# Routing one more row's quarter of the softmax block through the DMA transpose, and rebalancing the opening row normalisation between Pool and ScalarE

A Trainium2 kernel in raw Bass, reviewed for correctness before it was run.

## The reference

~~~python
import numpy as np
import jax
import jax.numpy as jnp
def _softmax(x, axis=-1):
    return jax.nn.softmax(x, axis=axis)
def _gelu(x):
    return jax.nn.gelu(x, approximate=True)
def _silu(x):
    return jax.nn.silu(x)
def _sigmoid(x):
    return jax.nn.sigmoid(x)
def _layernorm(x, axis=-1, eps=1e-05):
    m = jnp.mean(x, axis=axis, keepdims=True)
    v = jnp.var(x, axis=axis, keepdims=True)
    return (x - m) / jnp.sqrt(v + eps)
def _scatter_add(tgt, idx, src, axis=0):
    return tgt.at[idx].add(src)
def _segment_sum(src, seg, n):
    return jax.ops.segment_sum(src, seg, n)
kernel_name = 'mk_adj_resnorm_d2_adj_r2_a21315'
def setup_inputs(seed: int=0):
    np.random.seed(seed)
    _w = jnp.asarray
    def _rec_inputs():
        import jax
        import jax.numpy as jnp
        _gk = jax.random.key(seed)
        x = -0.000929 + 1 * jax.random.normal(jax.random.fold_in(_gk, 1), (4096, 128), jnp.float32)
        _a = jax.random.bernoulli(jax.random.fold_in(_gk, 2), 0.000976562, (4096, 4096))
        _af = _a.astype(jnp.float32)
        adj = _af
        return (x, adj)
    x, adj = _rec_inputs()
    def _L0_gnn_setup():
        import jax, jax.numpy as jnp
        import numpy as np
        N, D = (4096, 128)
        EDGE_PROB = 0.005
        COS_EPS = 1e-08
        key = jax.random.key(seed)
        kx, ka = jax.random.split(key)
        x = jax.random.normal(kx, (N, D), dtype=jnp.float32)
        adj = (jax.random.uniform(ka, (N, N)) < EDGE_PROB).astype(jnp.float32)
        return {'t': jnp.float32(0.0), 'x': x, 'adj': adj, 'alpha': jnp.float32(0.5), 'beta': jnp.float32(1.0)}
    _L0_gnn_all = _L0_gnn_setup()
    _L0_gnn_in = {k: v for k, v in _L0_gnn_all.items() if k in ('t', 'alpha', 'beta')}
    del _L0_gnn_all
    def _L1_gnn_setup():
        import jax, jax.numpy as jnp
        import numpy as np
        N = 8192
        IN_DIM = 128
        OUT_DIM = 128
        key = jax.random.key(seed)
        k1, k2, k3 = jax.random.split(key, 3)
        X = jax.random.normal(k1, (N, IN_DIM), dtype=jnp.float32)
        adjm = jax.random.uniform(k2, (N, N), dtype=jnp.float32)
        stdv = float(np.sqrt(2.0 / (IN_DIM + OUT_DIM)))
        weights = jax.random.uniform(k3, (IN_DIM, OUT_DIM), dtype=jnp.float32, minval=-stdv, maxval=stdv)
        return {'X': X, 'adjm': adjm, 'weights': weights}
    _L1_gnn_all = _L1_gnn_setup()
    _L1_gnn_in = {k: v for k, v in _L1_gnn_all.items() if k in ('weights',)}
    del _L1_gnn_all
    return {'x': x, 'adj': adj, 'L0_gnn_t': _L0_gnn_in['t'], 'L0_gnn_alpha': _L0_gnn_in['alpha'], 'L0_gnn_beta': _L0_gnn_in['beta'], 'L1_gnn_weights': _L1_gnn_in['weights']}
def reference(x, adj, L0_gnn_t, L0_gnn_alpha, L0_gnn_beta, L1_gnn_weights):
    import jax
    import jax.numpy as jnp
    def _L0_gnn_ref(t, x, adj, alpha, beta):
        import jax, jax.numpy as jnp
        import numpy as np
        N, D = (4096, 128)
        EDGE_PROB = 0.005
        COS_EPS = 1e-08
        deg = jnp.clip(adj.sum(axis=1), 1.0)
        dis = deg ** (-0.5)
        adj_norm = dis[:, None] * adj * dis[None, :]
        diffusion = adj_norm @ x - x
        norms = jnp.maximum(jnp.linalg.norm(x, axis=-1), COS_EPS)
        sim = x @ x.T / (norms[:, None] * norms[None, :])
        attn = jax.nn.softmax(beta * sim * adj, axis=1)
        attn = jax.lax.stop_gradient(attn)
        return diffusion + jax.nn.sigmoid(alpha) * (attn @ x - x)
    def _L1_gnn_ref(X, adjm, weights):
        import jax, jax.numpy as jnp
        import numpy as np
        N = 8192
        IN_DIM = 128
        OUT_DIM = 128
        XW = jnp.matmul(X, weights)
        Y = jnp.matmul(adjm, XW)
        return jax.nn.relu(Y)
    x = _layernorm(x + _L0_gnn_ref(L0_gnn_t, x, adj, L0_gnn_alpha, L0_gnn_beta), axis=-1)
    x = _layernorm(x + _L1_gnn_ref(x, adj, L1_gnn_weights), axis=-1)
    return x
_drawn_inputs = setup_inputs
def setup_inputs(seed=0):
    import zlib
    import numpy as np
    out = dict(_drawn_inputs(seed))
    spreads = {}
    factors = {}
    for name, (base, spread) in spreads.items():
        noise = np.random.default_rng([zlib.crc32(name.encode()), seed]).standard_normal(out[name].shape)
        drawn = base * np.exp(spread * noise) if base else spread * noise
        out[name] = jnp.asarray(drawn.astype(out[name].dtype))
    for name, factor in factors.items():
        out[name] = (out[name] * factor).astype(out[name].dtype)
    return out
~~~

## The kernel before

This version passed the check below.

Parts that the change does not touch are left out, as marked.

~~~python
from contextlib import ExitStack
import concourse.bass as bass
from concourse import mybir
ALU = mybir.AluOpType
ACT = mybir.ActivationFunctionType
AX = mybir.AxisListType
F32 = mybir.dt.float32
F16 = mybir.dt.float16
F8 = mybir.dt.float8e4
U8 = mybir.dt.uint8
U16 = mybir.dt.uint16
U32 = mybir.dt.uint32
I32 = mybir.dt.int32
P = 128
K = 2
BANK = 512
BYTE_TOP = (128, 8)
BYTE_F8_BITS = 0x40404040
BYTE_F8 = 2.0
XN_SCALE = 64.0
E_SCALE = 4096.0
X_SCALE = 4096.0
X1_SCALE = 256.0
LN_EPS = 1e-5
MIN_NORM = 1e-8
LOWEST = -3.0e38
def two_layer_gnn(nc, x, adj, alpha, beta, weights, out):
    N, D = x.shape
    R = N // P
    G = 4
    B = R // K
    Q = R // G
    CH = 1024
    C = N // CH
    TC = CH // P
    H = N // BANK
    TH = BANK // P
    LAG = 3
    TB = 4
    EXP_ORDER = (2, 3, 0, 1)
    ATTEND_ORDER = (0, 4, 1, 5, 2, 6, 3, 7)
    SLOT = (0, 2, 1, 3)
    FIRST_EXP = (0, 2, 3, 1)
    LAST_EXP = (0, 2, 3, 1)
    LAST_ATTEND = (0, 1, 4, 5, 6, 7, 2, 3)
    LATE_ATTEND = (0, 4, 5, 1, 2, 6, 7, 3)
    W = CH // 4
    assert D == P and C == 4 and H == 8 and R == 32 and Q == 8
    with ExitStack() as ctx:
        def sb(name, shape, dt):
            return ctx.enter_context(nc.sbuf_tensor(name, shape, dt))
        def psum(name, shape, dt):
            return ctx.enter_context(nc.psum_tensor(name, shape, dt))
        def sem(name):
            return ctx.enter_context(nc.semaphore(name))
# ... lines 56 to 106 left out
        norms2_done = sem("norms2_done")
        root_done = sem("root_done")
        floor_set = sem("floor_set")
        dve_step = sem("dve_step")
        rnorm_done = sem("rnorm_done")
        xn_done = [sem(f"xn_done{q}") for q in range(C)]
        xnt_turned = sem("xnt_turned")
        xnt_hi = sem("xnt_hi")
        xnt_lo = sem("xnt_lo")
        sign_done = sem("sign_done")
        signed = sem("signed")
        top_done = sem("top_done")
        great_done = sem("great_done")
# ... lines 120 to 139 left out
        e_hi = sem("e_hi")
        e_lo = sem("e_lo")
        ex_hi = sem("ex_hi")
        ex_lo = sem("ex_lo")
        ex_turned = [sem(f"ex_turned{n}") for n in range(2)]
        third_hi = sem("third_hi")
        third_lo = sem("third_lo")
        third_turned = sem("third_turned")
        attn_part = sem("attn_part")
        u_half = sem("u_half")
        attn_read = sem("attn_read")
        total_done = sem("total_done")
        deg_step = sem("deg_step")
# ... lines 153 to 187 left out
        ones = eT_parts[0:1, 1, 1, 0:2 * P].bitcast(F32)
        mean = [mv[:, n, 0:1] for n in range(G)]
        var = [mv[:, n, 1:2] for n in range(G)]
        words = [adj_bytes[:, q, :].bitcast(U32).rearrange("p (i w) -> p i w", i=C) for q in range(2)]
        spare = land[:, 0, :, :].rearrange("p i j -> p (i j)").bitcast(F16)
        third = spare[:, 0:2 * CH].rearrange("p (a j) -> p a j", a=2)
        thirdT = spare[:, 2 * CH:4 * CH].rearrange("p (t i) -> p t i", i=P)
        packed_half = [packed[:, m, :].bitcast(U16) for m in range(2)]
        stages = [land[:, 0, :, :].bitcast(U32), stage[:, :, :]]
        quads8 = [a.bitcast(F8).rearrange("p n (b i k) -> p b k n i", b=B, k=K) for a in stages]
        stage8 = [stage[:, n, :].bitcast(F8).rearrange("p (b i k) -> p b i k", b=B, k=K) for n in range(G)]
        def score_bank(h, start):
            return ps_e[:, h - 2 if h < 4 else h - 4, :] if start and h % 4 >= 2 else ps_s[:, h % 2, :]
        block = ctx.enter_context(nc.Block())
        @block.sync
        def _(sp):
            for q in range(C):
                sp.dma_start(x_b[:, 4 * q:4 * q + 4, :], x_v[:, 4 * q:4 * q + 4, :]).then_inc(x_loaded[q], 16)
            def land_piece(b, k, i):
                sp.dma_start(land[:, k % 2, i, :],
                             adj_v[b, k // K, k % K, :, i * CH:(i + 1) * CH]).then_inc(land_full[k % 2][i], 16)
            def turn_adj(m, q):
                sp.wait_ge(packed_done, 2 * m + 2)
                sp.dma_start_transpose(packT[:, bass.ds(m * W, W)].bitcast(U16).rearrange("p (a i) -> p a i", i=P),
                                       packed_half[q]).wait_op(x_loaded[0], 16, "sem-ge").then_inc(adj_turned, 16)
            def turn_ex(r, q, n):
                sp.wait_ge(ex_lo, 2 * r + (n + 1))
                sp.dma_start_transpose(eTx[:, q, n, :, :],
                                       e_parts[:, n, :, :].rearrange("p a j -> p (a j)")).wait_op(
                                           x_loaded[0], 16, "sem-ge").then_inc(ex_turned[n], 16)
            sp.dma_start(beta_c, beta.rearrange("(a o) -> a o", o=1).to_broadcast([P, 1])).then_inc(small_loaded, 16)
            sp.dma_start(alpha_c, alpha.rearrange("(a o) -> a o", o=1).to_broadcast([P, 1])).then_inc(small_loaded, 16)
            for k in range(G):
                for i in range(C):
                    if k >= 2:
                        sp.wait_ge(cast_done, (k - 2) * C + i + 1)
                    land_piece(0, k, i)
                    if k == G - 1 and i == 2:
# ... lines 226 to 229 left out
            def turn(b, k):
                r, q = b * G + (k - (G - 1)), 1 - k % 2
                turn_ex(r, q, 1)
                for i in range(C):
                    sp.wait_ge(cast_done, b * (G * C) + ((k - 2) * C + i + 1))
                    land_piece(b, k, i)
                if q == 0:
                    turn_adj(b * 2 + (k // 2 - 1), 1 - k // 2)
                turn_ex(r + 1, 1 - q, 0)
            for k in range(G):
                turn(1, k)
            with sp.Fori(2, Q) as b:
                for k in range(G):
                    turn(b, k)
            turn_ex(R - 3, 1, 1)
            turn_ex(R - 2, 0, 0)
            turn_ex(R - 2, 0, 1)
            turn_adj(R // 2 - 1, 1)
            turn_ex(R - 1, 1, 0)
            turn_ex(R - 1, 1, 1)
            sp.wait_ge(third_lo, 1)
            sp.dma_start_transpose(thirdT, third.rearrange("p a j -> p (a j)")).wait_op(
                x_loaded[0], 16, "sem-ge").then_inc(third_turned, 16)
            sp.wait_ge(e_turned, R * TB - 2)
            sp.wait_ge(ex_lo, 2 * R)
            sp.dma_start(wts, weights).then_inc(w_loaded, 16)
            with sp.Fori(0, Q - 1) as g:
                sp.wait_ge(out_done, g * G + G)
                sp.dma_start(out_v[g], u_b[:, bass.ds(g * 2, 2), :]).then_inc(out_stored, 16)
            for b in range(2):
                sp.wait_ge(out_done, R - 2 + 2 * b)
                sp.dma_start(out_v[Q - 1, :, b, :], u_b[:, B - 2 + b, :]).then_inc(out_stored, 16)
            sp.wait_ge(out_stored, 16 * (Q + 1))
        @block.gpsimd
        def _(pool):
            nc.gpsimd.memset(ones, 1.0)
            nc.gpsimd.memset(ident[:, :], 0.0).then_inc(ident_zero, 1)
            pool.wait_ge(ident_zero, 1)
            nc.gpsimd.affine_select(out=ident[:, :], in_=ident[:, :], compare_op=ALU.not_equal, fill=1.0, base=0,
                                    pattern=[[-1, P]], channel_multiplier=1).then_inc(ident_done, 1)
            def unit_rows(q):
                pool.wait_ge(rnorm_done, q + 1)
                nc.gpsimd.tensor_tensor(
                    early[:, q * CH:(q + 1) * CH].rearrange("p (r d) -> p r d", d=D), x_keep[:, q * TC:(q + 1) * TC, :],
                    norm_r[:, q * TC:(q + 1) * TC].unsqueeze(2).to_broadcast([P, TC, D]),
                    ALU.mult).then_inc(xn_done[q], 1)
            def sign_block(r, q, j, first=False):
                if not first:
                    pool.wait_ge(s_done, r * H - H)
                nc.gpsimd.tensor_tensor(xn_signed[:, q, :, :], xn_parts[:, :, bass.ds(r * P + (SLOT[j] - j) * P, P)],
                                        sign_beta.unsqueeze(2).to_broadcast([P, 2, P]), ALU.mult).then_inc(signed, 1)
            def pack(r, q, m, s, first=False):
                pool.wait_ge(cast_done, r * C + C)
                if q == 0:
                    if not first:
                        pool.wait_ge(adj_turned, m * 16 - 16)
                    nc.gpsimd.tensor_tensor(packed[:, s, :], words[q][:, 0, :], words[q][:, 1, :],
                                            ALU.add).then_inc(pack_step, 1)
                    pool.wait_ge(pack_step, m * 5 + 1)
                    nc.gpsimd.tensor_tensor(packed[:, s, :], packed[:, s, :], words[q][:, 2, :],
                                            ALU.add).then_inc(pack_step, 1)
                    pool.wait_ge(pack_step, m * 5 + 2)
                else:
                    pool.wait_ge(packed_done, r)
                    for i in range(C - 1):
                        nc.gpsimd.tensor_tensor(packed[:, s, :], packed[:, s, :], words[q][:, i, :],
                                                ALU.add).then_inc(pack_step, 1)
                        pool.wait_ge(pack_step, m * 5 + (3 + i))
                nc.gpsimd.tensor_tensor(packed[:, s, :], packed[:, s, :], words[q][:, 3, :],
                                        ALU.add).then_inc(packed_done, 1)
            def ex_high(r, q, n, first=False, place=0):
                pool.wait_ge(exp_done, r * C + (n + 1 + place))
                if not first:
                    pool.wait_ge(ex_turned[n], r * 16)
                nc.gpsimd.tensor_scalar(e_parts[:, n, 0, :], scores[:, q, (n + 2) * CH:(n + 3) * CH], E_SCALE, 1.0,
                                        ALU.mult, ALU.mult).wait_op(sign_done, 1, "sem-ge").then_inc(ex_hi, 1)
# ... lines 306 to 341 left out
            sign_block(3, 1, 3)
            pool.wait_ge(sigma_done, 1)
            minus_x(0)
            pack(2, 0, 1, 1, first=True)
# ... lines 346 to 366 left out
            sign_block(R - 2, 0, 2)
            pack(R - 3, 1, R // 2 - 2, 0)
            ex_high(R - 3, 1, 0)
            ex_high(R - 3, 1, 1)
            sign_block(R - 1, 1, 3)
            pack(R - 2, 0, R // 2 - 1, 1)
            pool.wait_ge(cast_done, C * R)
            pool.wait_ge(deg_step, 2 * C)
            deg_q = deg[:, :, :].rearrange("p c (m q) -> p c m q", q=2)
            nc.gpsimd.tensor_tensor(deg_q, deg_q, deg_unit[:, :, :].unsqueeze(2).to_broadcast([P, C, R // 2, 2]),
                                    ALU.mult).then_inc(deg_step, 1)
            pool.wait_ge(deg_step, 2 * C + 1)
            nc.gpsimd.tensor_tensor(deg[:, 0:2, :], deg[:, 0:2, :], deg[:, 2:4, :], ALU.add).then_inc(deg_step, 1)
            pool.wait_ge(deg_step, 2 * C + 2)
            nc.gpsimd.tensor_tensor(dis[:, :], deg[:, 0, :], deg[:, 1, :], ALU.add).then_inc(deg_step, 1)
            pool.wait_ge(deg_step, 2 * C + 3)
            nc.gpsimd.tensor_scalar(dis[:, :], dis[:, :], 1.0, 1.0, ALU.mult, ALU.max).then_inc(deg_done, 1)
            ex_high(R - 2, 0, 0)
            ex_high(R - 2, 0, 1)
            pack(R - 1, 1, R // 2 - 1, 1)
            pool.wait_ge(dis_done, 1)
            def y_rows(q):
                y_q = x_keep[:, q * TC:(q + 1) * TC, :]
                nc.gpsimd.tensor_tensor(y_q, y_q, norm_r[:, q * TC:(q + 1) * TC].unsqueeze(2).to_broadcast([P, TC, D]),
                                        ALU.mult).then_inc(y_done, 1)
            y_rows(0)
            y_rows(1)
            y_rows(2)
            ex_high(R - 1, 1, 0, place=1)
            ex_high(R - 1, 1, 1, place=1)
            pool.wait_ge(exp_done, R * C)
            pool.wait_ge(cast_done, R * C)
            nc.gpsimd.tensor_scalar(third[:, 0, :], scores[:, 1, CH:2 * CH], E_SCALE, 1.0,
                                    ALU.mult, ALU.mult).wait_op(sign_done, 1, "sem-ge").then_inc(third_hi, 1)
        @block.scalar
        def _(act):
            def squares(q):
                act.wait_ge(x_loaded[q], 16)
                nc.scalar.activation(early[:, q * CH:(q + 1) * CH],
                                     x_keep[:, q * TC:(q + 1) * TC, :].rearrange("p r d -> p (r d)"),
                                     ACT.Square).then_inc(squares_done, 1)
            def block_squares(q, a):
                if a == 0:
                    act.wait_ge(floor_set, 1)
                    act.wait_ge(x_loaded[q], 16)
                for r in range(q * TC + a * TC // 2, q * TC + (a + 1) * TC // 2):
                    ins = nc.scalar.activation(early[:, r * P:(r + 1) * P], x_keep[:, r, :], ACT.Square,
                                               accum_out=norm2[:, r, 0:1])
                if a == 1:
                    ins.then_inc(squares_done, 1)
            def norm_root(q):
                act.wait_ge(norms2_done, q + 1)
                nc.scalar.activation(norm[:, q * TC:(q + 1) * TC], norm[:, q * TC:(q + 1) * TC], ACT.Sqrt,
                                     scale=1.0 / (XN_SCALE * XN_SCALE)).then_inc(root_done, 1)
            def cast(r, q, i, first=False):
                if not first:
                    act.wait_ge(packed_done, r - 1)
                act.wait_ge(land_full[q][i], r * 8 + (16 - 8 * q))
                nc.scalar.activation(adj_bytes[:, q, i * CH:(i + 1) * CH], land[:, q, i, :], ACT.Copy,
                                     scale=float(BYTE_TOP[q] >> i), accum_out=deg[:, i, bass.ds(r, 1)]).then_inc(cast_done, 1)
            act.wait_ge(eps_set, 1)
            nc.scalar.activation(table_loads[0], eps_c, ACT.Sqrt)
            def turned_high(g):
                act.wait_ge(xnt_turned, g + 1)
                nc.scalar.activation(xn_parts[:, 0, g * BANK:(g + 1) * BANK], ps_e[:, g % 4, :],
                                     ACT.Copy).then_inc(xnt_hi, 1)
            squares(0)
            squares(1)
# ... lines 435 to 439 left out
            norm_root(2)
            block_squares(3, 1)
            turned_high(1)
            norm_root(3)
            turned_high(2)
            turned_high(3)
            cast(0, 0, 0, first=True)
            turned_high(4)
            turned_high(5)
            turned_high(6)
            turned_high(7)
            cast(0, 0, 1, first=True)
            nc.scalar.activation(table_loads[0], eps_c, ACT.Exp)
            cast(0, 0, 2, first=True)
            cast(0, 0, 3, first=True)
            cast(1, 1, 0, first=True)
            cast(1, 1, 1, first=True)
            def exps(r, q, i, order=EXP_ORDER):
                if i == order[0]:
                    act.wait_ge(max_done, r + 1)
                piece = scores[:, q, i * CH:(i + 1) * CH]
                nc.scalar.activation(piece, piece, ACT.Exp, bias=neg_max[q], scale=abs_beta,
                                     accum_out=csum[:, q, i:i + 1]).then_inc(exp_done, 1)
            def e_high(r, b, first=False, order=ATTEND_ORDER):
                act.wait_ge(e_turned, r * TB + (b + 1))
                if not first:
                    act.wait_ge(attn_part, r * H + (order.index(b) + 1 - H))
                nc.scalar.activation(eT_parts[:, b, 0, :], ps_e[:, b % 2, :], ACT.Copy,
                                     scale=E_SCALE).then_inc(e_hi, 1)
            def row(r, q, order=ATTEND_ORDER):
                for h in range(H):
                    if h % 2 == 0:
                        e_high(r, h // 2, order=order)
                    if h < C:
                        cast(r + 2, q, h)
                    else:
                        exps(r + 1, 1 - q, EXP_ORDER[h - C])
            exps(0, 0, 0, FIRST_EXP)
# ... lines 478 to 485 left out
            e_high(0, 3, first=True)
            act.wait_ge(small_loaded, 32)
            nc.scalar.activation(e_alpha, alpha_c, ACT.Exp, scale=-1.0).then_inc(alpha_exp, 1)
            cast(2, 0, 0)
            cast(2, 0, 1)
            cast(2, 0, 2)
            exps(1, 1, 2)
            exps(1, 1, 3)
            exps(1, 1, 0)
            exps(1, 1, 1)
            cast(2, 0, 3)
            row(1, 1, order=range(H))
            with act.Fori(2, R - 3, 2) as r:
                row(r, 0)
                row(r + 1, 1)
            def y_high(q):
                act.wait_ge(y_done, q + 1)
                nc.scalar.activation(y_parts[:, q * TC:(q + 1) * TC, 0, :], x_keep[:, q * TC:(q + 1) * TC, :],
                                     ACT.Copy).then_inc(y_hi, 1)
            e_high(R - 2, 0)
            e_high(R - 2, 1)
            act.wait_ge(deg_done, 1)
            nc.scalar.activation(dis[:, :], dis[:, :], ACT.Sqrt).then_inc(deg_root, 1)
            nc.scalar.activation(table_loads[1], eps_c, ACT.Exp)
            e_high(R - 2, 2)
            exps(R - 1, 1, 0, LAST_EXP)
            y_high(0)
            e_high(R - 2, 3)
            exps(R - 1, 1, 2, LAST_EXP)
            exps(R - 1, 1, 3, LAST_EXP)
            e_high(R - 1, 0, order=LATE_ATTEND)
            e_high(R - 1, 1, order=LATE_ATTEND)
            y_high(1)
            exps(R - 1, 1, 1, LAST_EXP)
            y_high(2)
            for t in range(3 * TC, R):
                ins = nc.scalar.activation(x_keep[:, t, :], x_keep[:, t, :], ACT.Copy, scale=norm_r[:, t:t + 1])
            ins.then_inc(y_done, 1)
            y_high(3)
            nc.scalar.activation(table_loads[2], eps_c, ACT.Sqrt)
            def root(r, n):
                act.wait_ge(var_done, r + 1)
                nc.scalar.activation(std[:, n:n + 1], var[n], ACT.Sqrt, bias=eps_c).then_inc(std_done, 1)
            def x1_high(r):
                act.wait_ge(x1_done, r + 1)
                nc.scalar.activation(x_parts[:, r, 0:D], u[:, r, :], ACT.Copy, scale=X1_SCALE).then_inc(x1_hi, 1)
            def step(r, n, first=False):
                root(r, n % 2)
                if not first:
# ... lines 535 to 560 left out
        def _(dve):
# ... lines 562 to 580 left out
            def xnt_low(g):
                dve.wait_ge(xnt_hi, g + 1)
                nc.vector.tensor_tensor(xn_parts[:, 1, g * BANK:(g + 1) * BANK], ps_e[:, g % 4, :],
                                        xn_parts[:, 0, g * BANK:(g + 1) * BANK], ALU.subtract).then_inc(xnt_lo, 1)
            norms2(0)
            rnorm(0)
# ... lines 587 to 597 left out
            link(nc.vector.tensor_scalar(sign_beta, sign_beta, -1.0, None, ALU.add))
            nc.vector.tensor_scalar(abs_beta, beta_c, sign_beta, None, ALU.mult).then_inc(sign_done, 1)
            xnt_low(2)
            xnt_low(3)
# ... lines 602 to 604 left out
            dve.wait_ge(great_spread, 1)
            link(nc.vector.tensor_scalar(pow2, ps_at[:, 2 * P:2 * P + 1], 1e-30, 1e30, ALU.max, ALU.min))
            link(nc.vector.tensor_scalar(pow2.bitcast(I32), pow2.bitcast(I32), 0x7F800000, None, ALU.bitwise_and))
            link(nc.vector.reciprocal(rpow2, pow2))
            nc.vector.tensor_scalar(x_up, rpow2, X_SCALE / XN_SCALE, None, ALU.mult).then_inc(scales_done, 1)
            xnt_low(5)
            def mask(r, q, h, start=False):
                dve.wait_ge(s_done, r * H + (h + 1))
                if not start and h < TB:
                    dve.wait_ge(e_turned, r * TB + (h + 1 - 2 * TB))
                if not start and h >= TB:
                    dve.wait_ge(ex_lo, 2 * r + (h // 2 - 1 - 4))
                dve.wait_ge(cast_done, r * C + (h // 2 + 1))
                o = h * BANK
                nc.vector.tensor_tensor_reduce(
                    scores[:, q, o:o + BANK].rearrange("p (k q) -> p k q", k=K),
                    score_bank(h, r == 0 if start else False).rearrange("p (k q) -> p k q", k=K),
                    adj_bytes[:, q, o:o + BANK].rearrange("p (q k) -> p k q", k=K),
                    1.0 / (XN_SCALE * XN_SCALE * (BYTE_TOP[q] >> (h // 2))), LOWEST, ALU.mult, ALU.max, cmax[:, q, h:h + 1]
                ).wait_op(sign_done, 1, "sem-ge").then_inc(scores_done, 1)
            def row_max(r, q):
                dve.wait_ge(scores_done, r * H + H)
                nc.vector.tensor_reduce(top, cmax[:, q, :], AX.X, ALU.max, negate=True).then_inc(top_done, 1)
                dve.wait_ge(top_done, r + 1)
                nc.vector.tensor_scalar(neg_max[q], top, abs_beta, None, ALU.mult).then_inc(max_done, 1)
            def e_low(r, b):
                dve.wait_ge(e_hi, r * TB + (b + 1))
                nc.vector.scalar_tensor_tensor(eT_parts[:, b, 1, :], ps_e[:, b % 2, :], E_SCALE,
                                               eT_parts[:, b, 0, :], ALU.mult, ALU.subtract).then_inc(e_lo, 1)
            def ex_low(r, q, n):
                dve.wait_ge(ex_hi, 2 * r + (n + 1))
                nc.vector.scalar_tensor_tensor(e_parts[:, n, 1, :], scores[:, q, (n + 2) * CH:(n + 3) * CH], E_SCALE,
                                               e_parts[:, n, 0, :], ALU.mult, ALU.subtract).then_inc(ex_lo, 1)
            def attn_add(r, q):
                dve.wait_ge(attn_part, r * H + H)
# ... lines 640 to 643 left out
                nc.vector.scalar_tensor_tensor(u[:, r, :], attn_ps[q][:, D:2 * D], gain, u[:, r, :],
                                               ALU.mult, ALU.add).then_inc(attn_read, 1)
            def total_step(r, q, n, start=False):
                if n == 0:
                    dve.wait_ge(exp_done, r * C + C)
                    ins = nc.vector.tensor_reduce(total, csum[:, q, :], AX.X, ALU.add)
                elif n == 1:
                    dve.wait_ge(total_done, 3 * r + 1)
                    ins = nc.vector.reciprocal(r_total, total)
                else:
# ... lines 654 to 656 left out
                    ins = nc.vector.tensor_scalar(gain, r_total, attn_scale, None, ALU.mult)
                ins.then_inc(total_done, 1)
            def x_low(q):
                dve.wait_ge(x_hi, q + 1)
# ... lines 661 to 703 left out
            def degrees():
                dve.wait_ge(deg_root, 1)
                link(nc.vector.reciprocal(dis[:, :], dis[:, :]))
                nc.vector.tensor_scalar(norm_r[:, :], dis[:, :], x_up, None, ALU.mult).then_inc(dis_done, 1)
                nc.vector.tensor_scalar(dis_out[:, :], dis[:, :], dif_scale, None, ALU.mult).then_inc(dis_done, 1)
            def y_low(q):
                dve.wait_ge(y_hi, q + 1)
                nc.vector.tensor_tensor(y_parts[:, q * TC:(q + 1) * TC, 1, :], x_keep[:, q * TC:(q + 1) * TC, :],
                                        y_parts[:, q * TC:(q + 1) * TC, 0, :], ALU.subtract).then_inc(y_lo, 1)
            def row(r, q, second=False, spread=None):
                for h in range(H):
                    if h < C:
                        mask(r + 1, 1 - q, h + C)
                    else:
                        mask(r + 2, q, h - C)
                    if h % 2 == 0:
                        e_low(r, h // 2)
                    if h == 1:
                        ex_low(r, q, 1)
                    if h == 3 and second:
                        total_step(r - 1, 1 - q, 0, True)
                    if h == 3:
# ... lines 726 to 745 left out
            dve.wait_ge(u_init, C)
            with dve.Fori(8, R - 15, 2) as r:
                row(r, 0)
                row(r + 1, 1)
            dve.wait_ge(adj_turned, 16 * 2)
            for n in range(C * (G - 1)):
                row(R - 14 + n, n % 2, spread=(n // C, n % C))
            mask(R - 1, 1, 4)
            e_low(R - 2, 0)
            ex_low(R - 2, 0, 1)
            mask(R - 1, 1, 5)
            mask(R - 1, 1, 6)
            degrees()
# ... lines 759 to 768 left out
            e_low(R - 1, 0)
            e_low(R - 1, 1)
            y_low(1)
            ex_low(R - 1, 1, 0)
            ex_low(R - 1, 1, 1)
            y_low(2)
            dve.wait_ge(third_hi, 1)
            nc.vector.scalar_tensor_tensor(third[:, 1, :], scores[:, 1, CH:2 * CH], E_SCALE, third[:, 0, :],
                                           ALU.mult, ALU.subtract).then_inc(third_lo, 1)
            attn_add(R - 2, 0)
            y_low(3)
            for n in range(3):
                total_step(R - 1, 1, n)
# ... lines 782 to 784 left out
            dve.wait_ge(adj_turned, 16 * (R // 2))
            def head0(r, n, first=False):
                ps = sum_ps[n] if first else ps_e[:, n, :]
                nc.vector.scalar_tensor_tensor(u[:, r, :], ps[:, 0:D], dis_out[:, bass.ds(r, 1)], u[:, r, :],
# ... lines 789 to 792 left out
                dve.wait_ge(sums_read, r + 1)
                nc.vector.bn_stats(stats[:, n % 2, :], u[:, r, :]).wait_op(sign_done, 1, "sem-ge").then_inc(bn_done, 1)
                dve.wait_ge(bn_done, r + 1)
                nc.vector.bn_aggr(mv[:, n % 2, :], stats[:, n % 2, :]).wait_op(sign_done, 1, "sem-ge").then_inc(var_done, 1)
            def x1_norm(r, q):
                dve.wait_ge(std_done, r + 1)
# ... lines 799 to 827 left out
            def relu_add(j, r, rows):
# ... lines 829 to 834 left out
                for n in range(rows):
                    dve.wait_ge(bn_done, R + r + n + 1)
                    ins = nc.vector.bn_aggr(mv[:, n, :], stats[:, n, :])
                ins.then_inc(var_done, 1)
            def x2_norm(j, r, rows):
                dve.wait_ge(std_done, R + j + 1)
# ... lines 841 to 859 left out
        def _(pe):
            pe.wait_ge(ident_done, 1)
            def keep_busy(n):
                for _ in range(n):
                    nc.tensor.matmul(ps_acc[:, 0:P], ident[:, :], ident[:, :], start=True, stop=True)
            keep_busy(24)
            def turn_rows(g):
                pe.wait_ge(xn_done[g // 2], 1)
                if g >= 4:
                    pe.wait_ge(xnt_lo, g - 3)
                for n in range(TH):
                    t = TH * g + SLOT[n]
                    ins = nc.tensor.transpose(ps_e[:, g % 4, n * P:(n + 1) * P], early[:, t * P:(t + 1) * P],
                                              ident[:, :])
                ins.then_inc(xnt_turned, 1)
            def cosines(r, q, h, start=False):
                if start:
                    pe.wait_ge(xnt_lo, max(h + 1, 6) if h >= 2 else h + 1)
                if h == 0:
                    pe.wait_ge(signed, r + 1)
# ... lines 880 to 884 left out
                for part, other in ((0, 0), (0, 1), (1, 0)):
                    ins = nc.tensor.matmul(score_bank(h, start), xn_signed[:, q, part, :], xn_parts[:, other, o:o + BANK],
                                           start=(part == 0 and other == 0), stop=(part == 1))
                ins.then_inc(s_done, 1)
            def turn_e(r, q, b, start=False, order=EXP_ORDER):
                if b % 2 == 0:
                    pe.wait_ge(exp_done, r * C + (order.index(b // 2) + 1))
                if not (start and b < 2):
                    pe.wait_ge(e_lo, r * TB + (b - 1))
                for n in range(TH):
                    t = TH * b + n
                    ins = nc.tensor.transpose(ps_e[:, b % 2, n * P:(n + 1) * P], scores[:, q, t * P:(t + 1) * P],
                                              ident[:, :])
                ins.then_inc(e_turned, 1)
            def attend(r, q, k, start=False, early=False, order=ATTEND_ORDER, last=False):
                b = order[k]
                if last and b in (2, 3):
                    pe.wait_ge(third_turned, 16)
                elif b < TB:
                    pe.wait_ge(e_lo, r * TB + (b + 1))
                else:
                    pe.wait_ge(ex_turned[b // 2 - 2], r * 16 + 16)
                if k == 0 and not early:
                    pe.wait_ge(attn_read, r - 1)
                if start:
                    if b % 2 == 0:
                        pe.wait_ge(*((x_lo, 1), (x_lo_dve, 1), (x_lo, 2), (x_lo_dve, 2))[b // 2])
                for n in range(TH):
                    t, slot = TH * b + SLOT[n], TH * (b % 2) + n
                    if last and b in (2, 3):
                        hi, lo = (thirdT[:, a * TC + slot, :] for a in range(2))
                    elif b < TB:
                        hi, lo = (eT_parts[:, b, a, n * P:(n + 1) * P] for a in range(2))
                    else:
                        hi, lo = (eTx[:, q, b // 2 - 2, a * TC + slot, :] for a in range(2))
                    nc.tensor.matmul(attn_ps[q][:, 0:2 * D], hi, x_parts[:, t, :],
                                     start=(k == 0 and n == 0), stop=(k == H - 1 and n == TH - 1),
                                     skip_group_check=True)
                    ins = nc.tensor.matmul(attn_ps[q][:, 0:D], lo, x_parts[:, t, 0:D],
                                           start=False, stop=(k == H - 1 and n == TH - 1), skip_group_check=True)
                ins.then_inc(attn_part, 1)
            y_tiles = [y_parts[:, t, :, :] for t in range(R)]
            def sums(r, i):
# ... lines 928 to 934 left out
                if i == C - 1:
                    ins.then_inc(rows_done, 1)
            def row(r, q, second=False):
                for h in range(H):
                    if h % 2 == 0:
# ... lines 940 to 952 left out
            turn_rows(3)
            keep_busy(5)
            turn_rows(4)
            turn_rows(5)
            pe.wait_ge(great_done, 1)
            nc.tensor.transpose(ps_at[0:1, 0:P], great, ident[:, :]).then_inc(great_turned, 1)
            keep_busy(3)
            pe.wait_ge(top_found, 1)
            nc.tensor.matmul(ps_at[:, 2 * P:2 * P + 1], ones, top[0:1, :],
                             start=True, stop=True).then_inc(great_spread, 1)
            turn_rows(6)
            turn_rows(7)
            for h in range(H):
                cosines(0, 0, h, start=True)
            def first_attend(k):
                attend(0, 0, k, start=True, early=True, order=range(H))
            cosines(1, 1, 0)
            cosines(1, 1, 1)
# ... lines 971 to 985 left out
            cosines(2, 0, 1)
            first_attend(3)
            first_attend(4)
            cosines(2, 0, 2)
            cosines(2, 0, 3)
            row(1, 1, second=True)
            with pe.Fori(2, R - 3, 2) as r:
                row(r, 0)
                row(r + 1, 1)
            turn_e(R - 2, 0, 0)
            cosines(R - 1, 1, 4)
            turn_e(R - 2, 0, 1)
            cosines(R - 1, 1, 5)
            attend(R - 3, 1, 5)
            cosines(R - 1, 1, 6)
            attend(R - 3, 1, 6)
            attend(R - 3, 1, 7)
            cosines(R - 1, 1, 7)
            def late_attend(k):
                attend(R - 2, 0, k, order=LATE_ATTEND)
            late_attend(0)
            turn_e(R - 2, 0, 2)
            late_attend(1)
            late_attend(2)
            late_attend(3)
            turn_e(R - 2, 0, 3)
            late_attend(4)
            late_attend(5)
            late_attend(6)
            late_attend(7)
            def last_attend(k):
                attend(R - 1, 1, k, order=LAST_ATTEND, last=True)
            def first_sums(i):
                for r in range(G - 1):
                    sums(r, i)
            turn_e(R - 1, 1, 0, order=LAST_EXP)
            turn_e(R - 1, 1, 1, order=LAST_EXP)
            first_sums(0)
# ... lines 1024 to 1037 left out
            def whole_row(r, n):
                pe.wait_ge(staged, r * C + C)
                pe.wait_ge(sums_read, r + (1 - G))
                for t in range(R):
# ... lines 1042 to 1044 left out
                    if t == 0:
                        ins.wait_op(ident_done, 1, "sem-ge")
                ins.then_inc(rows_done, 1)
            def z_w(j, q, rows, reuse=True):
# ... lines 1049 to 1090 left out
_INS = ["x", "adj", "L0_gnn_alpha", "L0_gnn_beta", "L1_gnn_weights"]
def kernel(**inputs):
# ... lines 1093 to 1098 left out
    for name in _INS:
        a = _np.ascontiguousarray(inputs[name])
        arrays[f"in_{name}"] = a
        args.append(nc.dram_tensor(f"in_{name}", a.shape, _mybir.dt.from_np(a.dtype), kind="ExternalInput").ap())
    res = nc.dram_tensor("out_0", (4096, 128), _mybir.dt.float32, kind="ExternalOutput").ap()
# ... lines 1104 to 1107 left out
~~~

## The change

Row 29 now treats its second quarter as the last row already did. Pool splits it into a high and a low fp16 part in a free piece of `land`, and one DMA transpose turns it, which saves two TensorE bank turns and their evacuation by ScalarE and VectorE. The running counts for turned and evacuated banks are corrected through `banks_before`, and the row is peeled out of the ScalarE and TensorE loops. At the start, ScalarE scales the last four row blocks while Pool scales the four before them, and TensorE turns the last two banks before it waits for the global maximum.

~~~diff
--- before.py
+++ after.py
@@ -43,8 +43,10 @@
     FIRST_EXP = (0, 2, 3, 1)
     LAST_EXP = (0, 2, 3, 1)
     LAST_ATTEND = (0, 1, 4, 5, 6, 7, 2, 3)
     LATE_ATTEND = (0, 4, 5, 1, 2, 6, 7, 3)
+    SIX_ATTEND = (0, 4, 1, 5, 6, 7, 2, 3)
+    SIX = 29
     W = CH // 4
     assert D == P and C == 4 and H == 8 and R == 32 and Q == 8
     with ExitStack() as ctx:
         def sb(name, shape, dt):
@@ -109,8 +111,9 @@
         floor_set = sem("floor_set")
         dve_step = sem("dve_step")
         rnorm_done = sem("rnorm_done")
         xn_done = [sem(f"xn_done{q}") for q in range(C)]
+        xn_half = sem("xn_half")
         xnt_turned = sem("xnt_turned")
         xnt_hi = sem("xnt_hi")
         xnt_lo = sem("xnt_lo")
         sign_done = sem("sign_done")
@@ -142,8 +145,9 @@
         ex_hi = sem("ex_hi")
         ex_lo = sem("ex_lo")
         ex_turned = [sem(f"ex_turned{n}") for n in range(2)]
         third_hi = sem("third_hi")
+        third_raised = sem("third_raised")
         third_lo = sem("third_lo")
         third_turned = sem("third_turned")
         attn_part = sem("attn_part")
         u_half = sem("u_half")
@@ -190,15 +194,18 @@
         var = [mv[:, n, 1:2] for n in range(G)]
         words = [adj_bytes[:, q, :].bitcast(U32).rearrange("p (i w) -> p i w", i=C) for q in range(2)]
         spare = land[:, 0, :, :].rearrange("p i j -> p (i j)").bitcast(F16)
         third = spare[:, 0:2 * CH].rearrange("p (a j) -> p a j", a=2)
-        thirdT = spare[:, 2 * CH:4 * CH].rearrange("p (t i) -> p t i", i=P)
+        thirdT = [spare[:, (1 + m) * 2 * CH:(2 + m) * 2 * CH].rearrange("p (t i) -> p t i", i=P) for m in range(2)]
+        raised = land[:, 0, C - 1, :]
         packed_half = [packed[:, m, :].bitcast(U16) for m in range(2)]
         stages = [land[:, 0, :, :].bitcast(U32), stage[:, :, :]]
         quads8 = [a.bitcast(F8).rearrange("p n (b i k) -> p b k n i", b=B, k=K) for a in stages]
         stage8 = [stage[:, n, :].bitcast(F8).rearrange("p (b i k) -> p b i k", b=B, k=K) for n in range(G)]
         def score_bank(h, start):
             return ps_e[:, h - 2 if h < 4 else h - 4, :] if start and h % 4 >= 2 else ps_s[:, h % 2, :]
+        def banks_before(r):
+            return r * TB - (2 if isinstance(r, int) and r > SIX else 0)
         block = ctx.enter_context(nc.Block())
         @block.sync
         def _(sp):
             for q in range(C):
@@ -240,18 +247,21 @@
                 turn(1, k)
             with sp.Fori(2, Q) as b:
                 for k in range(G):
                     turn(b, k)
-            turn_ex(R - 3, 1, 1)
+            def turn_third(m):
+                sp.wait_ge(third_lo, m + 1)
+                sp.dma_start_transpose(thirdT[m], third.rearrange("p a j -> p (a j)")).wait_op(
+                    x_loaded[0], 16, "sem-ge").then_inc(third_turned, 16)
+            turn_ex(SIX, 1, 1)
+            turn_third(0)
             turn_ex(R - 2, 0, 0)
             turn_ex(R - 2, 0, 1)
             turn_adj(R // 2 - 1, 1)
             turn_ex(R - 1, 1, 0)
             turn_ex(R - 1, 1, 1)
-            sp.wait_ge(third_lo, 1)
-            sp.dma_start_transpose(thirdT, third.rearrange("p a j -> p (a j)")).wait_op(
-                x_loaded[0], 16, "sem-ge").then_inc(third_turned, 16)
-            sp.wait_ge(e_turned, R * TB - 2)
+            turn_third(1)
+            sp.wait_ge(e_turned, R * TB - 4)
             sp.wait_ge(ex_lo, 2 * R)
             sp.dma_start(wts, weights).then_inc(w_loaded, 16)
             with sp.Fori(0, Q - 1) as g:
                 sp.wait_ge(out_done, g * G + G)
@@ -268,11 +278,12 @@
             nc.gpsimd.affine_select(out=ident[:, :], in_=ident[:, :], compare_op=ALU.not_equal, fill=1.0, base=0,
                                     pattern=[[-1, P]], channel_multiplier=1).then_inc(ident_done, 1)
             def unit_rows(q):
                 pool.wait_ge(rnorm_done, q + 1)
+                n = TC if q < C - 1 else TC // 2
                 nc.gpsimd.tensor_tensor(
-                    early[:, q * CH:(q + 1) * CH].rearrange("p (r d) -> p r d", d=D), x_keep[:, q * TC:(q + 1) * TC, :],
-                    norm_r[:, q * TC:(q + 1) * TC].unsqueeze(2).to_broadcast([P, TC, D]),
+                    early[:, q * CH:q * CH + n * P].rearrange("p (r d) -> p r d", d=D), x_keep[:, q * TC:q * TC + n, :],
+                    norm_r[:, q * TC:q * TC + n].unsqueeze(2).to_broadcast([P, n, D]),
                     ALU.mult).then_inc(xn_done[q], 1)
             def sign_block(r, q, j, first=False):
                 if not first:
                     pool.wait_ge(s_done, r * H - H)
@@ -369,8 +380,21 @@
             ex_high(R - 3, 1, 0)
             ex_high(R - 3, 1, 1)
             sign_block(R - 1, 1, 3)
             pack(R - 2, 0, R // 2 - 1, 1)
+            def third_high(m):
+                pool.wait_ge(exp_done, (SIX + 2 * m) * C + C)
+                pool.wait_ge(cast_done, (R - 1 + m) * C)
+                if m == 1:
+                    pool.wait_ge(third_turned, 16)
+                nc.gpsimd.tensor_scalar(third[:, 0, :], scores[:, 1, CH:2 * CH], E_SCALE, 1.0,
+                                        ALU.mult, ALU.mult).wait_op(sign_done, 1, "sem-ge").then_inc(third_hi, 1)
+            third_high(0)
+            nc.gpsimd.tensor_scalar(raised, scores[:, 1, CH:2 * CH], E_SCALE, 1.0,
+                                    ALU.mult, ALU.mult).then_inc(third_raised, 1)
+            pool.wait_ge(third_hi, 1)
+            pool.wait_ge(third_raised, 1)
+            nc.gpsimd.tensor_tensor(third[:, 1, :], raised, third[:, 0, :], ALU.subtract).then_inc(third_lo, 1)
             pool.wait_ge(cast_done, C * R)
             pool.wait_ge(deg_step, 2 * C)
             deg_q = deg[:, :, :].rearrange("p c (m q) -> p c m q", q=2)
             nc.gpsimd.tensor_tensor(deg_q, deg_q, deg_unit[:, :, :].unsqueeze(2).to_broadcast([P, C, R // 2, 2]),
@@ -393,12 +417,9 @@
             y_rows(1)
             y_rows(2)
             ex_high(R - 1, 1, 0, place=1)
             ex_high(R - 1, 1, 1, place=1)
-            pool.wait_ge(exp_done, R * C)
-            pool.wait_ge(cast_done, R * C)
-            nc.gpsimd.tensor_scalar(third[:, 0, :], scores[:, 1, CH:2 * CH], E_SCALE, 1.0,
-                                    ALU.mult, ALU.mult).wait_op(sign_done, 1, "sem-ge").then_inc(third_hi, 1)
+            third_high(1)
         @block.scalar
         def _(act):
             def squares(q):
                 act.wait_ge(x_loaded[q], 16)
@@ -442,11 +463,15 @@
             turned_high(1)
             norm_root(3)
             turned_high(2)
             turned_high(3)
-            cast(0, 0, 0, first=True)
+            act.wait_ge(rnorm_done, C)
+            for t in range(R - TC // 2, R):
+                ins = nc.scalar.activation(early[:, t * P:(t + 1) * P], x_keep[:, t, :], ACT.Copy, scale=norm_r[:, t:t + 1])
+            ins.then_inc(xn_half, 1)
             turned_high(4)
             turned_high(5)
+            cast(0, 0, 0, first=True)
             turned_high(6)
             turned_high(7)
             cast(0, 0, 1, first=True)
             nc.scalar.activation(table_loads[0], eps_c, ACT.Exp)
@@ -460,16 +485,16 @@
                 piece = scores[:, q, i * CH:(i + 1) * CH]
                 nc.scalar.activation(piece, piece, ACT.Exp, bias=neg_max[q], scale=abs_beta,
                                      accum_out=csum[:, q, i:i + 1]).then_inc(exp_done, 1)
             def e_high(r, b, first=False, order=ATTEND_ORDER):
-                act.wait_ge(e_turned, r * TB + (b + 1))
+                act.wait_ge(e_turned, banks_before(r) + (b + 1))
                 if not first:
                     act.wait_ge(attn_part, r * H + (order.index(b) + 1 - H))
                 nc.scalar.activation(eT_parts[:, b, 0, :], ps_e[:, b % 2, :], ACT.Copy,
                                      scale=E_SCALE).then_inc(e_hi, 1)
-            def row(r, q, order=ATTEND_ORDER):
+            def row(r, q, order=ATTEND_ORDER, six=False):
                 for h in range(H):
-                    if h % 2 == 0:
+                    if h % 2 == 0 and not (six and h >= TB):
                         e_high(r, h // 2, order=order)
                     if h < C:
                         cast(r + 2, q, h)
                     else:
@@ -494,24 +519,26 @@
             exps(1, 1, 0)
             exps(1, 1, 1)
             cast(2, 0, 3)
             row(1, 1, order=range(H))
-            with act.Fori(2, R - 3, 2) as r:
+            with act.Fori(2, R - 5, 2) as r:
                 row(r, 0)
                 row(r + 1, 1)
+            row(R - 4, 0)
+            row(SIX, 1, six=True)
             def y_high(q):
                 act.wait_ge(y_done, q + 1)
                 nc.scalar.activation(y_parts[:, q * TC:(q + 1) * TC, 0, :], x_keep[:, q * TC:(q + 1) * TC, :],
                                      ACT.Copy).then_inc(y_hi, 1)
-            e_high(R - 2, 0)
-            e_high(R - 2, 1)
+            e_high(R - 2, 0, order=SIX_ATTEND)
+            e_high(R - 2, 1, order=SIX_ATTEND)
             act.wait_ge(deg_done, 1)
             nc.scalar.activation(dis[:, :], dis[:, :], ACT.Sqrt).then_inc(deg_root, 1)
             nc.scalar.activation(table_loads[1], eps_c, ACT.Exp)
-            e_high(R - 2, 2)
+            e_high(R - 2, 2, order=SIX_ATTEND)
             exps(R - 1, 1, 0, LAST_EXP)
             y_high(0)
-            e_high(R - 2, 3)
+            e_high(R - 2, 3, order=SIX_ATTEND)
             exps(R - 1, 1, 2, LAST_EXP)
             exps(R - 1, 1, 3, LAST_EXP)
             e_high(R - 1, 0, order=LATE_ATTEND)
             e_high(R - 1, 1, order=LATE_ATTEND)
@@ -607,12 +634,14 @@
             link(nc.vector.tensor_scalar(pow2.bitcast(I32), pow2.bitcast(I32), 0x7F800000, None, ALU.bitwise_and))
             link(nc.vector.reciprocal(rpow2, pow2))
             nc.vector.tensor_scalar(x_up, rpow2, X_SCALE / XN_SCALE, None, ALU.mult).then_inc(scales_done, 1)
             xnt_low(5)
-            def mask(r, q, h, start=False):
+            def mask(r, q, h, start=False, back=False, third_row=False):
                 dve.wait_ge(s_done, r * H + (h + 1))
-                if not start and h < TB:
-                    dve.wait_ge(e_turned, r * TB + (h + 1 - 2 * TB))
+                if third_row:
+                    dve.wait_ge(third_lo, 1)
+                elif not start and h < TB:
+                    dve.wait_ge(e_turned, banks_before(r) + (h + 1 - 2 * TB) + (2 if back else 0))
                 if not start and h >= TB:
                     dve.wait_ge(ex_lo, 2 * r + (h // 2 - 1 - 4))
                 dve.wait_ge(cast_done, r * C + (h // 2 + 1))
                 o = h * BANK
@@ -627,9 +656,9 @@
                 nc.vector.tensor_reduce(top, cmax[:, q, :], AX.X, ALU.max, negate=True).then_inc(top_done, 1)
                 dve.wait_ge(top_done, r + 1)
                 nc.vector.tensor_scalar(neg_max[q], top, abs_beta, None, ALU.mult).then_inc(max_done, 1)
             def e_low(r, b):
-                dve.wait_ge(e_hi, r * TB + (b + 1))
+                dve.wait_ge(e_hi, banks_before(r) + (b + 1))
                 nc.vector.scalar_tensor_tensor(eT_parts[:, b, 1, :], ps_e[:, b % 2, :], E_SCALE,
                                                eT_parts[:, b, 0, :], ALU.mult, ALU.subtract).then_inc(e_lo, 1)
             def ex_low(r, q, n):
                 dve.wait_ge(ex_hi, 2 * r + (n + 1))
@@ -709,15 +738,15 @@
             def y_low(q):
                 dve.wait_ge(y_hi, q + 1)
                 nc.vector.tensor_tensor(y_parts[:, q * TC:(q + 1) * TC, 1, :], x_keep[:, q * TC:(q + 1) * TC, :],
                                         y_parts[:, q * TC:(q + 1) * TC, 0, :], ALU.subtract).then_inc(y_lo, 1)
-            def row(r, q, second=False, spread=None):
+            def row(r, q, second=False, spread=None, six=False):
                 for h in range(H):
                     if h < C:
                         mask(r + 1, 1 - q, h + C)
                     else:
-                        mask(r + 2, q, h - C)
-                    if h % 2 == 0:
+                        mask(r + 2, q, h - C, back=six, third_row=(six and h >= C + 2))
+                    if h % 2 == 0 and not (six and h >= TB):
                         e_low(r, h // 2)
                     if h == 1:
                         ex_low(r, q, 1)
                     if h == 3 and second:
@@ -748,9 +777,9 @@
                 row(r, 0)
                 row(r + 1, 1)
             dve.wait_ge(adj_turned, 16 * 2)
             for n in range(C * (G - 1)):
-                row(R - 14 + n, n % 2, spread=(n // C, n % C))
+                row(R - 14 + n, n % 2, spread=(n // C, n % C), six=(R - 14 + n == SIX))
             mask(R - 1, 1, 4)
             e_low(R - 2, 0)
             ex_low(R - 2, 0, 1)
             mask(R - 1, 1, 5)
@@ -771,9 +800,9 @@
             y_low(1)
             ex_low(R - 1, 1, 0)
             ex_low(R - 1, 1, 1)
             y_low(2)
-            dve.wait_ge(third_hi, 1)
+            dve.wait_ge(third_hi, 2)
             nc.vector.scalar_tensor_tensor(third[:, 1, :], scores[:, 1, CH:2 * CH], E_SCALE, third[:, 0, :],
                                            ALU.mult, ALU.subtract).then_inc(third_lo, 1)
             attn_add(R - 2, 0)
             y_low(3)
@@ -863,9 +892,12 @@
                 for _ in range(n):
                     nc.tensor.matmul(ps_acc[:, 0:P], ident[:, :], ident[:, :], start=True, stop=True)
             keep_busy(24)
             def turn_rows(g):
-                pe.wait_ge(xn_done[g // 2], 1)
+                if g == H - 1:
+                    pe.wait_ge(xn_half, 1)
+                else:
+                    pe.wait_ge(xn_done[g // 2], 1)
                 if g >= 4:
                     pe.wait_ge(xnt_lo, g - 3)
                 for n in range(TH):
                     t = TH * g + SLOT[n]
@@ -889,20 +921,20 @@
             def turn_e(r, q, b, start=False, order=EXP_ORDER):
                 if b % 2 == 0:
                     pe.wait_ge(exp_done, r * C + (order.index(b // 2) + 1))
                 if not (start and b < 2):
-                    pe.wait_ge(e_lo, r * TB + (b - 1))
+                    pe.wait_ge(e_lo, banks_before(r) + (b - 1))
                 for n in range(TH):
                     t = TH * b + n
                     ins = nc.tensor.transpose(ps_e[:, b % 2, n * P:(n + 1) * P], scores[:, q, t * P:(t + 1) * P],
                                               ident[:, :])
                 ins.then_inc(e_turned, 1)
-            def attend(r, q, k, start=False, early=False, order=ATTEND_ORDER, last=False):
+            def attend(r, q, k, start=False, early=False, order=ATTEND_ORDER, six=None):
                 b = order[k]
-                if last and b in (2, 3):
-                    pe.wait_ge(third_turned, 16)
+                if six is not None and b in (2, 3):
+                    pe.wait_ge(third_turned, 16 * six + 16)
                 elif b < TB:
-                    pe.wait_ge(e_lo, r * TB + (b + 1))
+                    pe.wait_ge(e_lo, banks_before(r) + (b + 1))
                 else:
                     pe.wait_ge(ex_turned[b // 2 - 2], r * 16 + 16)
                 if k == 0 and not early:
                     pe.wait_ge(attn_read, r - 1)
@@ -910,10 +942,10 @@
                     if b % 2 == 0:
                         pe.wait_ge(*((x_lo, 1), (x_lo_dve, 1), (x_lo, 2), (x_lo_dve, 2))[b // 2])
                 for n in range(TH):
                     t, slot = TH * b + SLOT[n], TH * (b % 2) + n
-                    if last and b in (2, 3):
-                        hi, lo = (thirdT[:, a * TC + slot, :] for a in range(2))
+                    if six is not None and b in (2, 3):
+                        hi, lo = (thirdT[six][:, a * TC + slot, :] for a in range(2))
                     elif b < TB:
                         hi, lo = (eT_parts[:, b, a, n * P:(n + 1) * P] for a in range(2))
                     else:
                         hi, lo = (eTx[:, q, b // 2 - 2, a * TC + slot, :] for a in range(2))
@@ -955,14 +987,13 @@
             turn_rows(4)
             turn_rows(5)
             pe.wait_ge(great_done, 1)
             nc.tensor.transpose(ps_at[0:1, 0:P], great, ident[:, :]).then_inc(great_turned, 1)
-            keep_busy(3)
+            turn_rows(6)
+            turn_rows(7)
             pe.wait_ge(top_found, 1)
             nc.tensor.matmul(ps_at[:, 2 * P:2 * P + 1], ones, top[0:1, :],
                              start=True, stop=True).then_inc(great_spread, 1)
-            turn_rows(6)
-            turn_rows(7)
             for h in range(H):
                 cosines(0, 0, h, start=True)
             def first_attend(k):
                 attend(0, 0, k, start=True, early=True, order=range(H))
@@ -988,19 +1019,33 @@
             first_attend(4)
             cosines(2, 0, 2)
             cosines(2, 0, 3)
             row(1, 1, second=True)
-            with pe.Fori(2, R - 3, 2) as r:
+            with pe.Fori(2, R - 5, 2) as r:
                 row(r, 0)
                 row(r + 1, 1)
+            row(R - 4, 0)
+            def six_attend(k):
+                attend(SIX, 1, k, order=SIX_ATTEND, six=0)
+            for h in range(H):
+                if h in (0, 2):
+                    turn_e(SIX, 1, h // 2)
+                if h < C:
+                    cosines(R - 2, 0, h + C)
+                else:
+                    cosines(R - 1, 1, h - C)
+                if h >= LAG:
+                    six_attend(h - LAG)
+                else:
+                    attend(R - 4, 0, h + H - LAG)
             turn_e(R - 2, 0, 0)
             cosines(R - 1, 1, 4)
             turn_e(R - 2, 0, 1)
             cosines(R - 1, 1, 5)
-            attend(R - 3, 1, 5)
+            six_attend(5)
             cosines(R - 1, 1, 6)
-            attend(R - 3, 1, 6)
-            attend(R - 3, 1, 7)
+            six_attend(6)
+            six_attend(7)
             cosines(R - 1, 1, 7)
             def late_attend(k):
                 attend(R - 2, 0, k, order=LATE_ATTEND)
             late_attend(0)
@@ -1013,9 +1058,9 @@
             late_attend(5)
             late_attend(6)
             late_attend(7)
             def last_attend(k):
-                attend(R - 1, 1, k, order=LAST_ATTEND, last=True)
+                attend(R - 1, 1, k, order=LAST_ATTEND, six=1)
             def first_sums(i):
                 for r in range(G - 1):
                     sums(r, i)
             turn_e(R - 1, 1, 0, order=LAST_EXP)
~~~

## The check

The check is the build for the chip, then a run in the instruction-level simulator with its race detector on. The run must end, and the outputs must be finite and agree with the reference within bounds. The ways it can end:

A. it passes
B. a data race: two accesses to the same memory (SBUF, PSUM or DRAM) that nothing orders, a PSUM bank conflict among them
C. a semaphore race: a wait that different increments can meet, or an increment or clear that is not ordered with a wait and can change what the wait sees
D. deadlock or hang: instructions wait on each other for ever, whether the build finds the cycle, the simulator stops, or the run times out
E. NaN or inf turns up in an output or on the way
F. wrong values: finite, but they differ from the reference by more than the check allows
G. a read of memory that was never written or still holds another tile's data, or an access out of bounds
H. the build refuses the kernel: no space, an operand or instruction that the hardware rules do not allow, or a check of the builder such as low-precision accumulation
I. the chip stops the program with an error

## The review, before the run

**Bank counts.** `e_turned`, `e_hi` and `e_lo` get 4 per row for rows 0–28 (116), 2 for row 29, 4 for row 30 and 2 for row 31, so 124. `banks_before` gives 116, 118 and 122 for rows 29, 30 and 31. SP's `R * TB - 4` is 124. Bank parity holds: row 30 starts at index 118, bank 0, and `turn_e` waits `e_lo >= 117`, the evacuation of row 29's bank 0.

**Peeled loops.** `Fori(2, R - 5, 2)` ends with rows 26 and 27, and rows 28 and 29 follow explicitly. On TensorE, `six_attend` covers k = 0–4 in the peeled loop and 5–7 after it. Row 28's attends 5–7 still come before `cosines(30, 0, 7)`, which protects `eTx`.

**Least trusted place: `mask` for row 30, h < 4.** It is called from VectorE's row 28 with `back=False`, so it waits `e_turned >= 118 + h - 7 = 111 + h`. The turn of row 28's bank h gives 113 + h, so the wait is two short.
- Program order covers it. `mask(30,0,0)` and `mask(30,0,1)` follow `e_low(28,0)` and `e_low(28,1)`, `mask(30,0,2)` follows `e_low(28,2)`, and `mask(30,0,3)` follows `e_low(28,3)`.
- Each `e_low` waits on `e_hi`, whose ScalarE producer waited for the matching `e_turned`. The order is transitive and no race remains.
- For row 31, `back` gives 117 + h, which is exact. h = 2, 3 wait `third_lo >= 1`, which follows both Pool reads of that quarter.

**Scratch in `land[:, 0]`.** `third`, `thirdT[0]`, `thirdT[1]` and `raised` take pieces 0, 1, 2 and 3, so they are disjoint. The first write waits `cast_done >= 124`, after row 30, the last user of that half. Row 31 uses the other half. Later staging into this half is not shown. It should follow row 31's attention, as it already had to for the old `thirdT`.

**Second use of `third`.** Pool waits `third_turned >= 16` before overwriting `third[:, 0]`. VectorE writes `third[:, 1]` only after `third_hi >= 2`. Pool's and VectorE's increments of `third_lo` are therefore ordered, and so are the two DMAs on `third_turned`. `attend` waits 16 or 32. It tests `six is not None`, so index 0 works.

**Pool read after write.** Pool instructions do not order its cores against each other (the Trainium skill, "GPSIMD Engine Reference"). The subtraction waits on both `third_hi` and `third_raised`.

**Deadlock.** Pool's third block needs `exp_done >= 120` and `cast_done >= 124`, both met by ScalarE's row 28. SP issues both `turn_ex` of row 29 before `turn_third(0)`, so Pool's `ex_high(30, …)` is not held behind it. `e_high(30, 2)` now waits `attn_part >= 239`. That needs `cosines(31,1,6)`, which needs only `mask(31,1,4)`, issued before `degrees()`. No cycle.

**Opening.** Pool writes blocks 24–27 and `turn_rows(6)` waits `xn_done[3]`. ScalarE writes 28–31 after `rnorm_done >= 4` and `turn_rows(7)` waits `xn_half`. Moving the spread matmul after `turn_rows(7)` needs `xnt_lo >= 4`, and `xnt_low(3)` precedes VectorE's wait on `great_spread`. The hidden `rnorm(3)` must precede `xnt_low(4)`. The three hidden lines before that wait fit the `great_turned` wait, the `top_found` reduce and `xnt_low(4)`, which puts `rnorm(3)` earlier.

**Numerics and build.** The high/low split, tile slots and `SLOT` order match row 31's path. Mixed fp32 and fp16 operands on Pool and `ACT.Copy` with a per-partition scale already appear. Two semaphores are added and no SBUF.

What remains is hidden code that might wait on an old bank total.

A 83%, B 6%, C 1%, D 5%, E 1%, F 2%, G 1%, H 1%, I 0%
Forecast: A

## The result

The version passed the check. It also gave the right result on a Trainium2 chip.

## Why

No part was run with a piece left out, so the outcome shows that the whole version holds. The orderings below come from reading the code.

**Bank totals.** `turn_e`, `e_high` and `e_low` each run four times for rows 0–28, twice for row 29, four times for row 30 and twice for row 31. The counts before rows 29, 30 and 31 are therefore 116, 118 and 122, and the final total is 124. `return r * TB - (2 if isinstance(r, int) and r > SIX else 0)` gives these numbers. SP's `R * TB - 4` is also 124.

With the old formula, TensorE at `turn_e(R - 2, 0, 0)` would wait for `e_lo` to reach 119 after only 118 increments. The 119th comes from `e_low(R - 2, 0)`, which needs `e_high(R - 2, 0)`. That would wait for `e_turned` to reach 121, which needs turns later in TensorE's own order. This would be a deadlock (not run).

**Rewriting `scores`.** Called from row 28, `mask` for row 30 waits for `e_turned` at 111 + h, although row 28's bank h is turn 113 + h. VectorE's program order makes up the difference. Masks 0 and 1 follow `e_low(28, 1)`, mask 2 follows `e_low(28, 2)` and mask 3 follows `e_low(28, 3)`. Each `e_low` waits on `e_hi`, whose producer waited for the matching turn.

For row 31, the masks with h = 2 and 3 have no turn of row 29 to wait for. `dve.wait_ge(third_lo, 1)` replaces that wait. Its increment comes after `pool.wait_ge(third_hi, 1)` and `pool.wait_ge(third_raised, 1)`, so after both Pool reads of that quarter. A bank count there would have tracked row 30's turns and left Pool's reads unordered (not run).

**One `third` buffer, two trips.** The chain is:
- Pool writes both halves, giving `third_lo` = 1.
- SP transposes, giving `third_turned` = 16.
- Pool waits for 16 and rewrites the high half, giving `third_hi` = 2.
- VectorE waits for 2 and rewrites the low half, giving `third_lo` = 2.
- SP transposes into `thirdT[1]`, giving `third_turned` = 32.

The two DMAs on `third_turned` are never in flight together, and the two engines that increment `third_lo` are ordered. `pool.wait_ge(third_turned, 16)` in the second trip states directly that Pool must not overwrite data the first transpose still reads. The same order also follows from further away: Pool's wait for `exp_done` at 128 comes after ScalarE's `e_high(R - 1, 0, order=LATE_ATTEND)`, which waits for `attn_part` at 241. That covers all of row 29's attends, two of which waited for `third_turned` at 16.

**Operand selection.** `attend` tests `six is not None`. A plain truth test would have treated `six=0` as absent and pointed row 29 at `eT_parts` banks 2 and 3, which row 29 never fills (not run). The accumulation flag depends on `k == 0 and n == 0`, so the new order does not move the group start.

**Scratch space.** `third`, `thirdT[0]`, `thirdT[1]` and `raised` fill pieces 0 to 3 of `land[:, 0]` without overlap. The first write waits for `cast_done` at 124, which covers row 30, the last row cast from that half.

**Opening.** Pool writes blocks 24–27 and ScalarE writes 28–31. `turn_rows(6)` and `turn_rows(7)` wait on `xn_done[3]` and `xn_half` respectively. The later spread matmul closes no cycle through `xnt_lo`: `turn_rows(7)` needs it at 4, and `xnt_low(3)` comes before VectorE's wait on `great_spread`. `xn_done[3]` and `xn_half` also depend on the hidden `rnorm(3)`.

**Not settled by the text.** The place of `rnorm(3)` and the waits before later staging into `land[:, 0]` are in lines left out. The pass shows that they fit in the run checked.

## On a chip

The simulator pass leaves open what the silicon does when Pool's eight cores run ahead of one another or when two transpose streams overlap. The Trainium skill ("GPSIMD Engine Reference" and "DMA: Bandwidth & Descriptors") describes both hazards; in the printed code, the new Pool subtraction waits for both Pool instructions whose results it reads, and every DMA transpose is issued from SP. The version also gave the right result on a Trainium2 chip.

## The review in hindsight

The forecast was right. The step that decided it was the work on `mask` for row 30: the review found the wait "two short" and then followed VectorE's order through `e_low`, `e_hi` and `e_turned` instead of stopping at the mismatch. The bank totals, the two uses of `third` and the sharing of `third_lo` were also closed with numbers or lines.

One step is weaker than it reads. The review says that later staging "should follow row 31's attention, as it already had to for the old `thirdT`". The old `thirdT` lay in piece 1 only, while `thirdT[1]` is now in piece 2 and `raised` in piece 3. The old requirement therefore says nothing certain about those pieces if staging waits piece by piece. The waits are in lines left out, so the review could not check them, and its closing sentence names only hidden bank totals as the remaining doubt.

## What to carry to other kernels

When one row of a pipeline skips some steps, recount every running total that those steps incremented, on every engine and for every later row. A wait that comes out too low is not by itself proof of a race: look for an earlier instruction on the same engine that already waited, through other engines, for the needed event. When a scratch buffer gets a second use, write out the full chain from the first reader to the second writer, and check that, where a wait counts only the first of two DMAs that share a semaphore, the two are never in flight together.
